# A change to a kernel

A Trainium2 kernel in raw Bass. Each change is traced through the code before it is run; then its result is given, and at the end why.

## The inputs

From the reference program:

~~~python
kernel_name = 'mk_decoder_postln_d1_seqx_r2_c735e5'
~~~

The reference program's inputs, by name, type and shape:

~~~text
x: float32 [16, 224, 512]
ctx_1024: float32 [16, 750, 512]
L0_attn_Wq: float32 [32, 32]
L0_attn_Wk: float32 [32, 32]
L0_attn_Wv: float32 [32, 32]
L0_attn_Wu: float32 [512, 512]
L0_attn_bu: float32 [512]
L0_xattn_Wq: float32 [512, 512]
L0_xattn_bq: float32 [512]
L0_xattn_Wk: float32 [512, 512]
L0_xattn_bk: float32 [512]
L0_xattn_Wv: float32 [512, 512]
L0_xattn_bv: float32 [512]
L0_ffn_wf: float32 [512, 512]
L0_ffn_uf: float32 [512, 512]
L0_ffn_bf: float32 [512]
L0_ffn_wi: float32 [512, 512]
L0_ffn_ui: float32 [512, 512]
L0_ffn_bi: float32 [512]
L0_ffn_wc: float32 [512, 512]
L0_ffn_uc: float32 [512, 512]
L0_ffn_bc: float32 [512]
L0_ffn_wo: float32 [512, 512]
L0_ffn_uo: float32 [512, 512]
L0_ffn_bo: float32 [512]
L0_ffn_in_c: float32 [512]
~~~

## The kernel

This version passes the check below. Parts that the changes do not touch are left out, as marked.

~~~python
from contextlib import ExitStack
import numpy as np
import concourse.bass as bass
from concourse import mybir
F32 = mybir.dt.float32
F32R = mybir.dt.float32r
BF16 = mybir.dt.bfloat16
ALU = mybir.AluOpType
ACT = mybir.ActivationFunctionType
AX = mybir.AxisListType
B, T, D = 16, 224, 512
H, C = 16, 32
TC = 2
R = T // TC
KC = D // 128
TX = 750
XC, XR = 6, 125
XH = TX // 2
G = 4
NG = H // G
NEG = -1.0e30
EPS = 1e-5
def wait(eng, sem, value):
    if not (isinstance(value, int) and value <= 0):
        eng.wait_ge(sem, value)
def within(n, end):
    return not isinstance(n, int) or 0 <= n < end
def load_weight(sp, buffer, landed, dram):
    sp.dma_start(buffer[:], dram.rearrange("(k p) e -> p k e", p=128)).then_inc(landed, 16)
def self_attention(nc, io, x1, raw, raw_in):
    with ExitStack() as ctx:
        def sb(name, shape, dt=F32):
            return ctx.enter_context(nc.sbuf_tensor("a_" + name, shape, dt))
        def sem(name):
            return ctx.enter_context(nc.semaphore("a_" + name))
        identity = sb("identity", [128, 128])
# ... lines 37 to 76 left out
        ps_s = ctx.enter_context(nc.psum_tensor("a_ps_s", [128, 3, 512], F32))
        ps_t = ctx.enter_context(nc.psum_tensor("a_ps_t", [128, 2, 512], F32))
        ps_w = ctx.enter_context(nc.psum_tensor("a_ps_w", [128, 512], F32))
        ps_y = ctx.enter_context(nc.psum_tensor("a_ps_y", [128, 2, 512], F32))
# ... lines 81 to 118 left out
        STEPS = B * NG
        def unit_bank(unit):
            return ps_t[0:R, int(unit > 0), 0:G * R].rearrange("p (h t) -> p h t", h=G)
        def transposed(pt0, pt1, g, unit):
            return (pt0[:, g % 2, :, R:T], pt1[:, g % 2, :, :], pt0[:, g % 2, :, 0:R])[unit]
# ... lines 124 to 145 left out
            def values(b, g):
                wait(sp, vl_done, NG * b + g - 3)
                sp.dma_start(v_raw[:, g, :, :], io["x"][b, :, 128 * g:128 * g + 128]
                             .rearrange("(c p) d -> p c d", p=R)).then_inc(v_in[g], 16)
            def residual_input(b):
                sp.dma_start(xres[:], io["x"][b].rearrange("(c p) d -> p c d", p=R)).then_inc(res_in, 16)
            def store(b):
                sp.wait_ge(xn_done, TC * (b + 1))
                sp.dma_start(x1[b].rearrange("(c p) d -> p c d", p=R), xn[:]).then_inc(stored, 16)
# ... lines 155 to 178 left out
        def _(pe):
# ... lines 180 to 252 left out
            PARTS = ((0, 3), (3, 8), (8, 2 + 3 * KC))
# ... lines 254 to 542 left out
def cross_attention(nc, io, x1, x2, raw, raw_in):
    with ExitStack() as ctx:
        def sb(name, shape, dt=F32):
            return ctx.enter_context(nc.sbuf_tensor("x_" + name, shape, dt))
        def sem(name):
            return ctx.enter_context(nc.semaphore("x_" + name))
        identity = sb("identity", [128, 128])
# ... lines 550 to 594 left out
        ps_s = ctx.enter_context(nc.psum_tensor("x_ps_s", [128, 4, 512], F32))
        ps_g = ctx.enter_context(nc.psum_tensor("x_ps_g", [128, 2, 512], F32))
        ps_h = ctx.enter_context(nc.psum_tensor("x_ps_h", [128, 2, 512], F32))
        bias_in = sem("bias_in")
        made = sem("made")
# ... lines 600 to 603 left out
        PREPARED = 2 * KC + 1
# ... lines 605 to 642 left out
        def pair(bank, k):
            return bank[:, k // 2, (k % 2) * T:(k % 2) * T + T]
        @block.sync
        def _(sp):
            def loads(b):
                wait(sp, x1b_done, b)
                wait(sp, x1t_done, b)
                wait(sp, rowbias_done, b)
                sp.dma_start(x1_raw[:], x1[b].rearrange("(c p) d -> p c d", p=R)).then_inc(x1_in, 16)
                wait(sp, ctl_done, KC * b)
                sp.dma_start(ct_raw[:], io["ct"][b].rearrange("(k p) t -> p k t", p=128)).then_inc(ct_in, 16)
                if within(b - 3, B):
                    store(b - 3)
                wait(sp, cxl_done, XC * b)
                sp.dma_start(cx_raw[:], io["cx"][b].rearrange("(c p) d -> p c d", p=XR)).then_inc(cx_in, 16)
            def store(b):
                sp.wait_ge(xn_done, TC * (b + 1))
                sp.dma_start(x2[b].rearrange("(c p) d -> p c d", p=R), xn[:]).then_inc(stored, 16)
            sp.dma_start(bv_all[:], io["xbv"].rearrange("(a d) -> a d", a=1).to_broadcast((R, D))).then_inc(bias_in, 16)
            with nc.allow_non_contiguous_dma(reason="biases by partition"):
                sp.dma_start(bq[:], io["xbq"].rearrange("(k p a) -> p k a", p=128, a=1)).then_inc(bias_in, 16)
                sp.dma_start(bk[:], io["xbk"].rearrange("(k p a) -> p k a", p=128, a=1)).then_inc(bias_in, 16)
            for b in range(3):
                loads(b)
            sp.wait_ge(prep_lo, PREPARED)
            for i, name in enumerate(("wf_t", "wi_t", "wc_t")):
                load_weight(sp, raw[i], raw_in[i], io[name])
            with sp.Fori(3, B) as b:
                loads(b)
            for b in range(B - 3, B):
                store(b)
            sp.wait_ge(stored, 16 * B)
# ... lines 675 to 757 left out
            def step(b):
                if within(b - 1, B):
                    p_turn(b - 1)
                if within(b, B):
                    zt(b)
                if within(b - 1, B):
                    ot(b - 1)
                if within(b, B):
                    s(b)
                if within(b + 1, B):
                    x1_turn(b + 1)
                if within(b - 1, B):
                    out(b - 1)
# ... lines 771 to 823 left out
            def step(b):
                if within(b - 1, B):
                    pth(b - 1)
                if within(b, B):
                    if not (isinstance(b, int) and b == 0):
                        cth(b)
                    zth(b)
                if within(b - 1, B):
                    oth(b - 1)
                if within(b, B):
                    cxh(b)
                    exp(b)
                if within(b + 1, B):
                    x1th(b + 1)
# ... lines 838 to 846 left out
        def _(dve):
# ... lines 848 to 861 left out
            def x1tl(b):
                wait(dve, x1th_done, b + 1)
                dve.tensor_tensor(x1t_lo[:, 0:2, :], ps_g[:, 0, 0:2 * T], x1t_hi[:, 0:2, :], ALU.subtract)
                dve.tensor_tensor(x1t_lo[:, 2:4, :], ps_g[:, 1, 0:2 * T], x1t_hi[:, 2:4, :], ALU.subtract).then_inc(x1tl_done, 1)
# ... lines 866 to 916 left out
            def inverse(b):
                wait(dve, exp_done, TC * (b + 1))
                wait(dve, r_done, TC * b)
                dve.reciprocal(rinv[:], rsum[:]).then_inc(rinv_done, 1)
            def norm(b):
                wait(dve, rstd_done, b + 1)
                wait(dve, stored, 16 * b)
                for c in range(TC):
                    dve.tensor_scalar(xn[:, c, :], r[:, c, :], mv[:, c, 0:1], rstd[:, c, :], ALU.subtract, ALU.mult)\
                       .then_inc(xn_done, 1)
            def step(b, odd):
                if within(b - 1, B):
                    ptl(b - 1)
                if within(b, B):
                    row_bias(b)
                if within(b - 2, B):
                    statistics(b - 2)
                if within(b, B):
                    ztl(b)
                if within(b - 2, B):
                    norm(b - 2)
                if within(b - 1, B):
                    otl(b - 1)
                if within(b, B):
                    row_max(b)
                if within(b + 1, B):
                    x1tl(b + 1)
                if within(b - 1, B):
                    residual(b - 1, 1 - odd)
                if within(b, B):
                    inverse(b)
# ... lines 948 to 956 left out
        def _(pool):
            pool.memset(identity[:], 1.0).then_inc(made, 1)
            pool.memset(mhalf[:], -0.5).then_inc(made, 1)
            pool.memset(ones[:], 1.0).then_inc(made, 1)
            pool.wait_ge(made, 3)
            pool.affine_select(out=identity[:], in_=identity[:], compare_op=ALU.is_equal, fill=0.0, base=0,
                               pattern=[[-1, 128]], channel_multiplier=1).then_inc(made, 1)
            pool.wait_ge(bias_in, 48)
            pool.memset(ct_hi[:, :, TX:TX + 2].bitcast(F32), 0.0).then_inc(pad_done, 1)
            pool.memset(ct_lo[:, :, TX:TX + 2].bitcast(F32), 0.0).then_inc(pad_done, 1)
            def residual_bias(b, odd):
                wait(pool, x1_in, 16 * (b + 1))
                wait(pool, r_done, TC * (b - 1))
                pool.tensor_tensor(x1b[:, odd, :, :], x1_raw[:], bv_all[:, :].rearrange("p (a d) -> p a d", a=1).to_broadcast((R, TC, D)),
                                   ALU.add).then_inc(x1b_done, 1)
            def ctl(b):
                for k in range(KC):
                    wait(pool, cth_done, KC * b + k + 1)
                    pool.tensor_tensor(ct_lo[:, k, 0:TX], ct_raw[:, k, :], ct_hi[:, k, 0:TX], ALU.subtract).then_inc(ctl_done, 1)
            def cxl(b):
                for j in range(XC):
                    wait(pool, cxh_done, XC * b + j + 1)
                    pool.tensor_tensor(cx_lo[:, j, :], cx_raw[:, j, :], cx_hi[:, j, :], ALU.subtract).then_inc(cxl_done, 1)
            def power(b):
                wait(pool, veps_done, b + 1)
                wait(pool, xn_done, TC * b)
                pool.tensor_tensor(rstd[:], veps[:], mhalf[:], ALU.pow).then_inc(rstd_done, 1)
            def step(b, odd):
                if within(b, B):
                    residual_bias(b, odd)
                    ctl(b)
                if within(b - 2, B):
                    power(b - 2)
                if within(b, B):
                    cxl(b)
            for b in range(4):
                step(b, b % 2)
            with pool.Fori(2, B // 2) as i:
                for odd in range(2):
                    step(2 * i + odd, odd)
            for b in range(B, B + 2):
                step(b, b % 2)
def feed_forward(nc, io, x2, out, raw, raw_in):
    with ExitStack() as ctx:
        c_hi = ctx.enter_context(nc.sbuf_tensor("f_c_hi", [128, KC, T], F32R))
        c_lo = ctx.enter_context(nc.sbuf_tensor("f_c_lo", [128, KC, T], F32R))
        identity = ctx.enter_context(nc.sbuf_tensor("f_identity", [128, 128], F32))
        wo, uo = (tuple(ctx.enter_context(nc.sbuf_tensor(f"f_{n}_{part}", [128, KC, D], F32R)) for part in ("hi", "lo"))
                  for n in ("wo", "uo"))
        recurrence(nc, io, x2, identity, c_hi, c_lo, wo, uo, raw, raw_in)
        output_gate(nc, io, x2, out, identity, c_hi, c_lo, wo, uo)
def recurrence(nc, io, x2, identity, c_hi, c_lo, wo, uo, raw, raw_in):
    GATES = ("f", "i", "c")
    HC = KC // 2
    with ExitStack() as ctx:
        def sb(name, shape, dt=F32):
            return ctx.enter_context(nc.sbuf_tensor("f_" + name, shape, dt))
        def sem(name):
            return ctx.enter_context(nc.semaphore("f_" + name))
        w = {n: (sb(n + "_hi", [128, KC, D], F32R), sb(n + "_lo", [128, KC, D], F32R))
             for n in ("wf", "wi", "wc", "uf", "ui", "uc")}
        plan = [(io[n + "_t"], *w[n]) for n in w] + [(io["uo_t"], *uo), (io["wo_t"], *wo)]
        bias = sb("bias", [128, 3, KC])
        bias_raw = sb("bias_raw", [128, 3, KC])
        c0 = sb("c0", [128, KC])
        x2_raw = sb("x2_raw", [R, TC, D])
        xt_hi = sb("xt_hi", [128, KC, T], F32R)
        xt_lo = sb("xt_lo", [128, KC, T], F32R)
        gate = sb("gate", [128, 3, KC, T])
        keep = sb("keep", [128, KC, T])
        fresh = sb("fresh", [128, KC, T])
        c = sb("c", [128, KC, T])
        ps_gate = ctx.enter_context(nc.psum_tensor("f_ps_gate", [128, 6, 512], F32))
        ps_x = ctx.enter_context(nc.psum_tensor("f_ps_x", [128, 2, 512], F32))
        made = sem("made")
        w_rounded = sem("w_rounded")
        w_split = sem("w_split")
        b_in = sem("b_in")
        bias_done = sem("bias_done")
        x2_in = sem("x2_in")
        xt_done = sem("xt_done")
        xth_done = sem("xth_done")
        xtl_done = sem("xtl_done")
        xpart_done = sem("xpart_done")
        gate_done = sem("gate_done")
        act_done = sem("act_done")
        c_start = sem("c_start")
        keep_done = sem("keep_done")
        fresh_done = sem("fresh_done")
        sum_done = sem("sum_done")
        c_done = sem("c_done")
        ch_done = sem("ch_done")
        cl_done = sem("cl_done")
        block = ctx.enter_context(nc.Block())
        def region(bank, k):
            return ps_gate[:, bank, k * T:k * T + T]
        @block.sync
        def _(sp):
            def load(b):
                wait(sp, xt_done, b)
                sp.dma_start(x2_raw[:], x2[b].rearrange("(c p) d -> p c d", p=R)).then_inc(x2_in, 16)
            load(0)
            with nc.allow_non_contiguous_dma(reason="biases by partition"):
                for j, n in enumerate(GATES):
                    sp.dma_start(bias_raw[:, j, :], io["b" + n].rearrange("(k p) -> p k", p=128)).then_inc(b_in, 16)
                sp.dma_start(c0[:], io["in_c"].rearrange("(k p) -> p k", p=128)).then_inc(b_in, 16)
            for i in range(3, len(plan)):
                sp.wait_ge(w_split, i - 2)
                load_weight(sp, raw[i % 3], raw_in[i % 3], plan[i][0])
            with sp.Fori(1, B) as b:
                load(b)
        @block.gpsimd
        def _(pool):
            pool.memset(identity[:], 1.0).then_inc(made, 1)
            pool.memset(keep[:], 0.0).then_inc(made, 1)
            pool.wait_ge(made, 2)
            pool.affine_select(out=identity[:], in_=identity[:], compare_op=ALU.is_equal, fill=0.0, base=0,
                               pattern=[[-1, 128]], channel_multiplier=1).then_inc(made, 1)
            for i in range(6, 8):
                _, hi, lo = plan[i]
                pool.wait_ge(raw_in[i % 3], 16 * (i // 3 + 2))
                pool.wait_ge(w_split, i)
                pool.tensor_copy(hi[:], raw[i % 3][:]).then_inc(w_rounded, 1)
                pool.wait_ge(w_rounded, i + 1)
                pool.tensor_tensor(lo[:], raw[i % 3][:], hi[:], ALU.subtract).then_inc(w_split, 1)
        @block.tensor
        def _(pe):
            pe.wait_ge(made, 3)
            def x_turn(b):
                wait(pe, x2_in, 16 * (b + 1))
                wait(pe, xtl_done, b)
                for k in range(KC):
                    for q in range(TC):
                        mm = pe.transpose(ps_x[:, k // 2, (k % 2) * T + q * R:(k % 2) * T + q * R + R],
                                          x2_raw[:, q, 128 * k:128 * k + 128], identity[0:R, 0:R])
                mm.then_inc(xt_done, 1)
            def x_part(b):
                wait(pe, xtl_done, b + 1)
                for half in range(2):
                    for j, n in enumerate(GATES):
                        bank = 3 * half + j
                        if isinstance(b, int) and b == 0 and half == 0:
                            pe.wait_ge(w_split, j + 1)
                        wait(pe, act_done, 6 * (b - 1) + bank + 1)
                        for k2 in range(HC):
                            i = 0
                            for wp, xp in ((0, xt_hi), (1, xt_hi), (0, xt_lo)):
                                for k in range(KC):
                                    m = HC * half + k2
                                    mm = pe.matmul(region(bank, k2), w["w" + n][wp][:, k, 128 * m:128 * m + 128], xp[:, k, :],
                                                   start=(k2 == 0 and i == 0), stop=False, skip_group_check=True)
                                    i += 1
                mm.then_inc(xpart_done, 1)
            def c_part(b):
                wait(pe, cl_done, 2 * (b + 1))
                for half in range(2):
                    for j, n in enumerate(GATES):
                        bank = 3 * half + j
                        if isinstance(b, int) and b == 0 and half == 0:
                            pe.wait_ge(w_split, 3 + j + 1)
                        for k2 in range(HC):
                            i = 0
                            for up, cp in ((0, c_hi), (1, c_hi), (0, c_lo)):
                                for k in range(KC):
                                    m = HC * half + k2
                                    mm = pe.matmul(region(bank, k2), w["u" + n][up][:, k, 128 * m:128 * m + 128], cp[:, k, :],
                                                   start=False, stop=(i == 3 * KC - 1), skip_group_check=True)
                                    i += 1
                        mm.then_inc(gate_done, 1)
            def step(b, more=True):
                x_part(b)
                if more:
                    x_turn(b + 1)
                c_part(b)
            x_turn(0)
            step(0)
            with pe.Fori(1, B - 1) as b:
                step(b)
            step(B - 1, more=False)
        @block.scalar
        def _(act):
            act.wait_ge(b_in, 64)
            act.activation(bias[:, 0:2, :], bias_raw[:, 0:2, :], ACT.Copy, scale=0.5).then_inc(bias_done, 1)
            act.activation(bias[:, 2, :], bias_raw[:, 2, :], ACT.Copy).then_inc(bias_done, 1)
            act.wait_ge(bias_done, 2)
            def xth(b):
                wait(act, xt_done, b + 1)
                wait(act, xpart_done, b)
                act.activation(xt_hi[:, 0:2, :], ps_x[:, 0, 0:2 * T], ACT.Copy)
                act.activation(xt_hi[:, 2:4, :], ps_x[:, 1, 0:2 * T], ACT.Copy).then_inc(xth_done, 1)
            def gates(b):
                for half in range(2):
                    for j in range(3):
                        wait(act, gate_done, 6 * b + 3 * half + j + 1)
                        wait(act, sum_done, 2 * (b - 1) + half + 1)
                        for k2 in range(HC):
                            m = HC * half + k2
                            a = act.activation(gate[:, j, m, :], region(3 * half + j, k2), ACT.Tanh, bias=bias[:, j, m:m + 1],
                                               scale=0.5 if j < 2 else 1.0)
                        a.then_inc(act_done, 1)
            def step(b, more=True):
                if more:
                    xth(b + 1)
                gates(b)
            for i in range(6):
                act.wait_ge(raw_in[i % 3], 16 * (i // 3 + 2))
                act.activation(plan[i][1][:], raw[i % 3][:], ACT.Copy).then_inc(w_rounded, 1)
                if i == 0:
                    xth(0)
            step(0)
            with act.Fori(1, B - 1) as b:
                step(b)
            step(B - 1, more=False)
        @block.vector
        def _(dve):
            def start():
                dve.wait_ge(b_in, 64)
                dve.wait_ge(made, 2)
                for k in range(KC):
                    dve.tensor_scalar(c[:, k, :], keep[:, k, :], c0[:, k:k + 1], None, ALU.add).then_inc(c_start, 1)
                dve.wait_ge(c_start, KC)
                dve.tensor_copy(c_hi[:], c[:]).then_inc(c_start, 1)
                dve.wait_ge(c_start, KC + 1)
                dve.tensor_tensor(c_lo[:], c[:], c_hi[:], ALU.subtract).then_inc(cl_done, 2)
            def xtl(b):
                wait(dve, xth_done, b + 1)
                dve.tensor_tensor(xt_lo[:, 0:2, :], ps_x[:, 0, 0:2 * T], xt_hi[:, 0:2, :], ALU.subtract)
                dve.tensor_tensor(xt_lo[:, 2:4, :], ps_x[:, 1, 0:2 * T], xt_hi[:, 2:4, :], ALU.subtract).then_inc(xtl_done, 1)
            def state(b):
                for half in range(2):
                    n = 2 * b + half
                    cols = slice(HC * half, HC * half + HC)
                    wait(dve, act_done, 6 * b + 3 * half + 1)
                    dve.scalar_tensor_tensor(out=keep[:, cols, :], in0=gate[:, 0, cols, :], scalar=1.0, in1=c[:, cols, :],
                                             op0=ALU.add, op1=ALU.mult).then_inc(keep_done, 1)
                    wait(dve, act_done, 6 * b + 3 * half + 3)
                    dve.scalar_tensor_tensor(out=fresh[:, cols, :], in0=gate[:, 1, cols, :], scalar=1.0, in1=gate[:, 2, cols, :],
                                             op0=ALU.add, op1=ALU.mult).then_inc(fresh_done, 1)
                    wait(dve, keep_done, n + 1)
                    wait(dve, fresh_done, n + 1)
                    dve.tensor_tensor(keep[:, cols, :], keep[:, cols, :], fresh[:, cols, :], ALU.add).then_inc(sum_done, 1)
                    wait(dve, sum_done, n + 1)
                    dve.tensor_scalar(c[:, cols, :], keep[:, cols, :], 0.5, None, ALU.mult).then_inc(c_done, 1)
                for half in range(2):
                    n = 2 * b + half
                    cols = slice(HC * half, HC * half + HC)
                    wait(dve, c_done, n + 1)
                    wait(dve, gate_done, 6 * (b + 1))
                    dve.tensor_copy(c_hi[:, cols, :], c[:, cols, :]).then_inc(ch_done, 1)
                    wait(dve, ch_done, n + 1)
                    dve.tensor_tensor(c_lo[:, cols, :], c[:, cols, :], c_hi[:, cols, :], ALU.subtract).then_inc(cl_done, 1)
            def step(b, more=True):
                if more:
                    xtl(b + 1)
                state(b)
            for i in range(6):
                dve.wait_ge(w_rounded, i + 1)
                dve.tensor_tensor(plan[i][2][:], raw[i % 3][:], plan[i][1][:], ALU.subtract).then_inc(w_split, 1)
                if i == 0:
                    xtl(0)
                if i == 1:
                    start()
            step(0)
            with dve.Fori(1, B - 1) as b:
                step(b)
            step(B - 1, more=False)
def output_gate(nc, io, x2, out, identity, c_hi, c_lo, wo, uo):
    SLOTS = 4
    with ExitStack() as ctx:
        def sb(name, shape, dt=F32):
            return ctx.enter_context(nc.sbuf_tensor("o_" + name, shape, dt))
        def sem(name):
            return ctx.enter_context(nc.semaphore("o_" + name))
# ... lines 1230 to 1232 left out
        x2_raw = sb("x2_raw", [R, SLOTS, TC, D])
        xt_hi = sb("xt_hi", [128, 2, KC, T], F32R)
        xt_lo = sb("xt_lo", [128, 2, KC, T], F32R)
        pre = sb("pre", [R, 2, TC, D])
# ... lines 1237 to 1243 left out
        ps_x = ctx.enter_context(nc.psum_tensor("o_ps_x", [128, 2, 2, 512], F32))
        ps_o = ctx.enter_context(nc.psum_tensor("o_ps_o", [128, 2, 2, 512], F32))
        made = sem("made")
        bo_in = sem("bo_in")
        x2_in = [sem(f"x2_in{i}") for i in range(SLOTS)]
        base_mm = sem("base_mm")
        base_done = sem("base_done")
        xt_done = sem("xt_done")
        xth_done = sem("xth_done")
        xtl_done = sem("xtl_done")
# ... lines 1254 to 1265 left out
        def _(sp):
            sp.dma_start(bo_all[:], io["bo"].rearrange("(a d) -> a d", a=1).to_broadcast((R, D))).then_inc(bo_in, 16)
            def load(n, u):
                wait(sp, r_done, n - SLOTS + 1)
                sp.dma_start(x2_raw[:, u, :, :], x2[n].rearrange("(c p) d -> p c d", p=R)).then_inc(x2_in[u], 16)
            def store(n, s):
                sp.wait_ge(y_done, n + 1)
                sp.dma_start(out[n].rearrange("(c p) d -> p c d", p=R), y[:, s, :, :]).then_inc(stored[s], 16)
            for u in range(SLOTS):
                load(u, u)
            with sp.Fori(1, B // SLOTS) as i:
                for u in range(SLOTS):
                    load(SLOTS * i + u, u)
                    store(SLOTS * (i - 1) + u, u % 2)
            for u in range(SLOTS):
                store(B - SLOTS + u, u % 2)
            for s in range(2):
                sp.wait_ge(stored[s], 16 * (B // 2))
        @block.tensor
        def _(pe):
            for q in range(TC):
                i = 0
                for cp, up in ((c_hi, 0), (c_hi, 1), (c_lo, 0)):
                    for k in range(KC):
                        mm = pe.matmul(ps_o[0:R, 0, q, :], cp[:, k, q * R:q * R + R], uo[up][:, k, :],
                                       start=(i == 0), stop=(i == 3 * KC - 1))
                        i += 1
            mm.then_inc(base_mm, 1)
            def turn(i, u):
                n, s = SLOTS * i + u, u % 2
                if not within(n, B):
                    return
                wait(pe, x2_in[u % SLOTS], 16 * (i + u // SLOTS + 1))
                wait(pe, xtl_done, n - 1)
                for k in range(KC):
                    for q in range(TC):
                        mm = pe.transpose(ps_x[:, s, k // 2, (k % 2) * T + q * R:(k % 2) * T + q * R + R],
                                          x2_raw[:, u % SLOTS, q, 128 * k:128 * k + 128], identity[0:R, 0:R])
                mm.then_inc(xt_done, 1)
            def product(i, u):
                n, s = SLOTS * i + u, u % 2
                wait(pe, xtl_done, n + 1)
                wait(pe, pre_done, n - 1)
                if s == 0:
                    pe.wait_ge(base_done, 1)
                for q in range(TC):
                    j = 0
                    for xp, wp in ((xt_hi, 0), (xt_hi, 1), (xt_lo, 0)):
                        for k in range(KC):
                            mm = pe.matmul(ps_o[0:R, s, q, :], xp[:, s, k, q * R:q * R + R], wo[wp][:, k, :],
                                           start=(j == 0), stop=(j == 3 * KC - 1))
                            j += 1
                mm.then_inc(o_done, 1)
            turn(0, 0)
            def steps(i):
                for u in range(SLOTS):
                    turn(i, u + 1)
                    product(i, u)
            steps(0)
            with pe.Fori(1, B // SLOTS - 1) as i:
                steps(i)
            steps(B // SLOTS - 1)
        @block.scalar
        def _(act):
            def xth(n, u):
                if not within(n, B):
                    return
                wait(act, xt_done, n + 1)
                wait(act, o_done, n - 1)
                for k in range(2):
                    a = act.activation(xt_hi[:, u % 2, 2 * k:2 * k + 2, :], ps_x[:, u % 2, k, 0:2 * T], ACT.Copy)
                a.then_inc(xth_done, 1)
            def tanh(n, u):
                if not within(n, B):
                    return
                wait(act, pre_done, n + 1)
                wait(act, r_done, n - 1)
                act.activation(h[:, u % 2, :, :], pre[:, u % 2, :, :], ACT.Tanh).then_inc(h_done, 1)
            xth(0, 0)
            def steps(i):
                for u in range(SLOTS):
                    xth(SLOTS * i + u + 1, u + 1)
                    tanh(SLOTS * i + u, u)
            steps(0)
            with act.Fori(1, B // SLOTS - 1) as i:
                steps(i)
            steps(B // SLOTS - 1)
# ... lines 1353 to 1359 left out
            def xtl(n, u):
                if not within(n, B):
                    return
                s = u % 2
                wait(dve, xth_done, n + 1)
                for k in range(2):
                    v = dve.tensor_tensor(xt_lo[:, s, 2 * k:2 * k + 2, :], ps_x[:, s, k, 0:2 * T], xt_hi[:, s, 2 * k:2 * k + 2, :],
                                          ALU.subtract)
                v.then_inc(xtl_done, 1)
# ... lines 1369 to 1413 left out
        def _(pool):
            pool.memset(mhalf[:], -0.5).then_inc(made, 1)
            pool.wait_ge(made, 1)
            def residual(n, u):
                wait(pool, h_done, n + 1)
                wait(pool, y_done, n - 1)
                pool.tensor_tensor(r[:, u % 2, :, :], h[:, u % 2, :, :], x2_raw[:, u, :, :], ALU.add).then_inc(r_done, 1)
            def power(n, u):
                wait(pool, veps_done, n + 1)
                wait(pool, y_done, n - 1)
                pool.tensor_tensor(rstd[:, u % 2, :, :], veps[:, u % 2, :, :], mhalf[:], ALU.pow).then_inc(rstd_done, 1)
            def steps(i):
                for u in range(SLOTS):
                    residual(SLOTS * i + u, u)
                    power(SLOTS * i + u, u)
            steps(0)
            with pool.Fori(1, B // SLOTS) as i:
                steps(i)
def decoder(nc, io, out):
    x1 = nc.dram_tensor("x1_scratch", (B, T, D), F32, kind="Internal").ap()
    x2 = nc.dram_tensor("x2_scratch", (B, T, D), F32, kind="Internal").ap()
    with ExitStack() as ctx:
        raw = [ctx.enter_context(nc.sbuf_tensor(f"w_raw{i}", [128, KC, D], F32)) for i in range(3)]
        raw_in = [ctx.enter_context(nc.semaphore(f"w_raw_in{i}")) for i in range(3)]
# ... lines 1438 to 1440 left out
def kernel(**inputs):
# ... lines 1442 to 1467 left out
    arrays, io = {}, {}
    for name, array in laid_out.items():
        arrays["in_" + name] = np.ascontiguousarray(array)
        io[name] = nc.dram_tensor("in_" + name, array.shape, F32, kind="ExternalInput").ap()
    out = nc.dram_tensor("out", (B, T, D), F32, kind="ExternalOutput").ap()
# ... lines 1473 to 1476 left out
~~~

## The check

Each version is built for the chip and then run in the instruction-level simulator with its race detector on. The run must end, and the outputs must be finite and agree with the reference within bounds. A version can fail by a data race, a semaphore race, a deadlock, NaN or inf, wrong values, a read of memory that it has not written, or a refusal by the build. The simulator fills memory that was never written with NaN and refuses most reads of bytes that still belong to an earlier tile. The race detector takes semaphore waits and drains, with what follows from them, as order. Queue order serves between TensorE's matmuls and transposes, except in the row-tile case below; on another engine it does not order a compute instruction's write after an earlier compute instruction's read, whatever the distance. It also counts as data races, when nothing orders them, two engines on one PSUM bank and 32-partition quadrant, reads included; two matmuls from different row tiles of one tiling mode into one bank and quadrant; and two Pool instructions in which different Q7 cores both read or both write the same 16 partitions, the cores being counted from each operand's start partition. A wait on an engine's compute instruction covers its earlier compute instructions. Most reads of SBUF or PSUM bytes last written under another tensor's name are refused, padding included.

## Change 1, to the kernel above

~~~diff
--- before.py
+++ after.py
@@ -1001,225 +1001,293 @@
         c_hi = ctx.enter_context(nc.sbuf_tensor("f_c_hi", [128, KC, T], F32R))
         c_lo = ctx.enter_context(nc.sbuf_tensor("f_c_lo", [128, KC, T], F32R))
         identity = ctx.enter_context(nc.sbuf_tensor("f_identity", [128, 128], F32))
-        wo, uo = (tuple(ctx.enter_context(nc.sbuf_tensor(f"f_{n}_{part}", [128, KC, D], F32R)) for part in ("hi", "lo"))
-                  for n in ("wo", "uo"))
-        recurrence(nc, io, x2, identity, c_hi, c_lo, wo, uo, raw, raw_in)
-        output_gate(nc, io, x2, out, identity, c_hi, c_lo, wo, uo)
-def recurrence(nc, io, x2, identity, c_hi, c_lo, wo, uo, raw, raw_in):
+        wf, wi = (tuple(ctx.enter_context(nc.sbuf_tensor(f"f_{n}_{part}", [128, KC, D], F32R)) for part in ("hi", "lo"))
+                  for n in ("wf", "wi"))
+        recurrence(nc, io, x2, identity, c_hi, c_lo, wf, wi, raw, raw_in)
+        output_gate(nc, io, x2, out, identity, c_hi, c_lo, wi, wf)
+def recurrence(nc, io, x2, identity, c_hi, c_lo, wf, wi, raw, raw_in):
     GATES = ("f", "i", "c")
     HC = KC // 2
+    TILES = 3 * KC
     with ExitStack() as ctx:
         def sb(name, shape, dt=F32):
             return ctx.enter_context(nc.sbuf_tensor("f_" + name, shape, dt))
         def sem(name):
             return ctx.enter_context(nc.semaphore("f_" + name))
-        w = {n: (sb(n + "_hi", [128, KC, D], F32R), sb(n + "_lo", [128, KC, D], F32R))
-             for n in ("wf", "wi", "wc", "uf", "ui", "uc")}
-        plan = [(io[n + "_t"], *w[n]) for n in w] + [(io["uo_t"], *uo), (io["wo_t"], *wo)]
+        w = {"wf": wf, "wi": wi}
+        w |= {n: (sb(n + "_hi", [128, KC, D], F32R), sb(n + "_lo", [128, KC, D], F32R)) for n in ("wc", "uf", "ui", "uc")}
+        plan = [(io[n + "_t"], *w[n]) for n in ("wf", "wi", "wc", "uf", "ui", "uc")] + [(io["uo_t"], *wf), (io["wo_t"], *wi)]
         bias = sb("bias", [128, 3, KC])
-        bias_raw = sb("bias_raw", [128, 3, KC])
         c0 = sb("c0", [128, KC])
-        x2_raw = sb("x2_raw", [R, TC, D])
-        xt_hi = sb("xt_hi", [128, KC, T], F32R)
-        xt_lo = sb("xt_lo", [128, KC, T], F32R)
+        x2_raw = sb("x2_raw", [R, 2, TC, D])
+        xt_hi = sb("xt_hi", [128, KC, 2, T], F32R)
+        xt_lo = sb("xt_lo", [128, KC, 2, T], F32R)
+        xg_early = sb("xg_early", [128, 2, 3, HC, 2, T])
+        xg_late = sb("xg_late", [128, 3, HC, 2, T])
         gate = sb("gate", [128, 3, KC, T])
-        keep = sb("keep", [128, KC, T])
+        state = sb("state", [128, KC, T])
+        kept = sb("kept", [128, KC, T])
         fresh = sb("fresh", [128, KC, T])
-        c = sb("c", [128, KC, T])
         ps_gate = ctx.enter_context(nc.psum_tensor("f_ps_gate", [128, 6, 512], F32))
         ps_x = ctx.enter_context(nc.psum_tensor("f_ps_x", [128, 2, 512], F32))
         made = sem("made")
         w_rounded = sem("w_rounded")
         w_split = sem("w_split")
         b_in = sem("b_in")
-        bias_done = sem("bias_done")
-        x2_in = sem("x2_in")
+        x2_in = [sem(f"x2_in{i}") for i in range(2)]
         xt_done = sem("xt_done")
         xth_done = sem("xth_done")
         xtl_done = sem("xtl_done")
         xpart_done = sem("xpart_done")
+        xg_done = sem("xg_done")
         gate_done = sem("gate_done")
+        add_done = sem("add_done")
         act_done = sem("act_done")
         c_start = sem("c_start")
-        keep_done = sem("keep_done")
+        kept_done = sem("kept_done")
         fresh_done = sem("fresh_done")
-        sum_done = sem("sum_done")
-        c_done = sem("c_done")
+        state_done = sem("state_done")
         ch_done = sem("ch_done")
         cl_done = sem("cl_done")
         block = ctx.enter_context(nc.Block())
         def region(bank, k):
             return ps_gate[:, bank, k * T:k * T + T]
+        def pre(odd_pair, half, j):
+            return xg_late[:, j] if half else xg_early[:, odd_pair, j]
         @block.sync
         def _(sp):
-            def load(b):
-                wait(sp, xt_done, b)
-                sp.dma_start(x2_raw[:], x2[b].rearrange("(c p) d -> p c d", p=R)).then_inc(x2_in, 16)
-            load(0)
+            def load(b, a):
+                if not within(b, B):
+                    return
+                wait(sp, xt_done, b - 1)
+                sp.dma_start(x2_raw[:, a, :, :], x2[b].rearrange("(c p) d -> p c d", p=R)).then_inc(x2_in[a], 16)
+            load(0, 0)
+            load(1, 1)
             with nc.allow_non_contiguous_dma(reason="biases by partition"):
                 for j, n in enumerate(GATES):
-                    sp.dma_start(bias_raw[:, j, :], io["b" + n].rearrange("(k p) -> p k", p=128)).then_inc(b_in, 16)
+                    sp.dma_start(bias[:, j, :], io["b" + n].rearrange("(k p) -> p k", p=128)).then_inc(b_in, 16)
                 sp.dma_start(c0[:], io["in_c"].rearrange("(k p) -> p k", p=128)).then_inc(b_in, 16)
             for i in range(3, len(plan)):
                 sp.wait_ge(w_split, i - 2)
                 load_weight(sp, raw[i % 3], raw_in[i % 3], plan[i][0])
-            with sp.Fori(1, B) as b:
-                load(b)
+            with sp.Fori(1, B // 2) as i:
+                for a in range(2):
+                    load(2 * i + a, a)
         @block.gpsimd
         def _(pool):
             pool.memset(identity[:], 1.0).then_inc(made, 1)
-            pool.memset(keep[:], 0.0).then_inc(made, 1)
+            pool.memset(state[:], 0.0).then_inc(made, 1)
             pool.wait_ge(made, 2)
             pool.affine_select(out=identity[:], in_=identity[:], compare_op=ALU.is_equal, fill=0.0, base=0,
                                pattern=[[-1, 128]], channel_multiplier=1).then_inc(made, 1)
+            pool.wait_ge(xpart_done, TILES * (B // 2))
             for i in range(6, 8):
                 _, hi, lo = plan[i]
                 pool.wait_ge(raw_in[i % 3], 16 * (i // 3 + 2))
-                pool.wait_ge(w_split, i)
                 pool.tensor_copy(hi[:], raw[i % 3][:]).then_inc(w_rounded, 1)
                 pool.wait_ge(w_rounded, i + 1)
                 pool.tensor_tensor(lo[:], raw[i % 3][:], hi[:], ALU.subtract).then_inc(w_split, 1)
         @block.tensor
         def _(pe):
             pe.wait_ge(made, 3)
-            def x_turn(b):
-                wait(pe, x2_in, 16 * (b + 1))
-                wait(pe, xtl_done, b)
+            def x_turn(b, a):
+                if not within(b, B):
+                    return
+                wait(pe, x2_in[a], 8 * (b - a) + 16)
+                if a == 0:
+                    wait(pe, xg_done, (TILES // 2) * b)
+                else:
+                    wait(pe, xtl_done, b)
                 for k in range(KC):
                     for q in range(TC):
                         mm = pe.transpose(ps_x[:, k // 2, (k % 2) * T + q * R:(k % 2) * T + q * R + R],
-                                          x2_raw[:, q, 128 * k:128 * k + 128], identity[0:R, 0:R])
+                                          x2_raw[:, a, q, 128 * k:128 * k + 128], identity[0:R, 0:R])
                 mm.then_inc(xt_done, 1)
-            def x_part(b):
-                wait(pe, xtl_done, b + 1)
+            def x_part(pair, half):
+                if not within(pair, B // 2):
+                    return
+                wait(pe, xtl_done, 2 * pair + 2)
+                for j, n in enumerate(GATES):
+                    if isinstance(pair, int) and pair == 0 and half == 0:
+                        pe.wait_ge(w_split, j + 1)
+                    for k2 in range(HC):
+                        t = 6 * half + 2 * j + k2
+                        m = slice(128 * (HC * half + k2), 128 * (HC * half + k2) + 128)
+                        if t >= 2:
+                            wait(pe, xg_done, TILES * pair + t - 1)
+                        i = 0
+                        for wp, xp in ((0, xt_hi), (1, xt_hi), (0, xt_lo)):
+                            for k in range(KC):
+                                mm = pe.matmul(ps_x[:, t % 2, 0:2 * T], w["w" + n][wp][:, k, m], xp[:, k, :, :],
+                                               start=(i == 0), stop=(i == 3 * KC - 1))
+                                i += 1
+                        mm.then_inc(xpart_done, 1)
+            def c_part(b, half):
+                wait(pe, cl_done, 2 * (b + 1))
+                for j, n in enumerate(GATES):
+                    bank = 3 * half + j
+                    if isinstance(b, int) and b == 0 and half == 0:
+                        pe.wait_ge(w_split, 3 + j + 1)
+                    wait(pe, add_done, 6 * (b - 1) + bank + 1)
+                    for k2 in range(HC):
+                        i = 0
+                        m = slice(128 * (HC * half + k2), 128 * (HC * half + k2) + 128)
+                        for up, cp in ((0, c_hi), (1, c_hi), (0, c_lo)):
+                            for k in range(KC):
+                                mm = pe.matmul(region(bank, k2), w["u" + n][up][:, k, m], cp[:, k, :],
+                                               start=(k2 == 0 and i == 0), stop=(i == 3 * KC - 1), skip_group_check=True)
+                                i += 1
+                    mm.then_inc(gate_done, 1)
+            def pair_steps(i):
+                c_part(2 * i, 0)
+                x_turn(2 * i + 3, 1)
+                c_part(2 * i, 1)
+                x_part(i + 1, 0)
                 for half in range(2):
-                    for j, n in enumerate(GATES):
-                        bank = 3 * half + j
-                        if isinstance(b, int) and b == 0 and half == 0:
-                            pe.wait_ge(w_split, j + 1)
-                        wait(pe, act_done, 6 * (b - 1) + bank + 1)
-                        for k2 in range(HC):
-                            i = 0
-                            for wp, xp in ((0, xt_hi), (1, xt_hi), (0, xt_lo)):
-                                for k in range(KC):
-                                    m = HC * half + k2
-                                    mm = pe.matmul(region(bank, k2), w["w" + n][wp][:, k, 128 * m:128 * m + 128], xp[:, k, :],
-                                                   start=(k2 == 0 and i == 0), stop=False, skip_group_check=True)
-                                    i += 1
-                mm.then_inc(xpart_done, 1)
-            def c_part(b):
-                wait(pe, cl_done, 2 * (b + 1))
-                for half in range(2):
-                    for j, n in enumerate(GATES):
-                        bank = 3 * half + j
-                        if isinstance(b, int) and b == 0 and half == 0:
-                            pe.wait_ge(w_split, 3 + j + 1)
-                        for k2 in range(HC):
-                            i = 0
-                            for up, cp in ((0, c_hi), (1, c_hi), (0, c_lo)):
-                                for k in range(KC):
-                                    m = HC * half + k2
-                                    mm = pe.matmul(region(bank, k2), w["u" + n][up][:, k, 128 * m:128 * m + 128], cp[:, k, :],
-                                                   start=False, stop=(i == 3 * KC - 1), skip_group_check=True)
-                                    i += 1
-                        mm.then_inc(gate_done, 1)
-            def step(b, more=True):
-                x_part(b)
-                if more:
-                    x_turn(b + 1)
-                c_part(b)
-            x_turn(0)
-            step(0)
-            with pe.Fori(1, B - 1) as b:
-                step(b)
-            step(B - 1, more=False)
+                    c_part(2 * i + 1, half)
+                x_part(i + 1, 1)
+                x_turn(2 * i + 4, 0)
+            x_turn(0, 0)
+            x_turn(1, 1)
+            for half in range(2):
+                x_part(0, half)
+            x_turn(2, 0)
+            pair_steps(0)
+            with pe.Fori(1, B // 2 - 2) as i:
+                pair_steps(i)
+            for i in range(B // 2 - 2, B // 2):
+                pair_steps(i)
         @block.scalar
         def _(act):
             act.wait_ge(b_in, 64)
-            act.activation(bias[:, 0:2, :], bias_raw[:, 0:2, :], ACT.Copy, scale=0.5).then_inc(bias_done, 1)
-            act.activation(bias[:, 2, :], bias_raw[:, 2, :], ACT.Copy).then_inc(bias_done, 1)
-            act.wait_ge(bias_done, 2)
-            def xth(b):
+            def xth(b, a):
+                if not within(b, B):
+                    return
                 wait(act, xt_done, b + 1)
-                wait(act, xpart_done, b)
-                act.activation(xt_hi[:, 0:2, :], ps_x[:, 0, 0:2 * T], ACT.Copy)
-                act.activation(xt_hi[:, 2:4, :], ps_x[:, 1, 0:2 * T], ACT.Copy).then_inc(xth_done, 1)
-            def gates(b):
+                wait(act, xpart_done, (TILES // 2) * (b - a))
+                act.activation(xt_hi[:, 0:2, a, :], ps_x[:, 0, 0:2 * T].rearrange("p (k t) -> p k t", k=2), ACT.Copy)
+                act.activation(xt_hi[:, 2:4, a, :], ps_x[:, 1, 0:2 * T].rearrange("p (k t) -> p k t", k=2), ACT.Copy).then_inc(xth_done, 1)
+            def x_gates(pair, odd_pair, half):
+                if not within(pair, B // 2):
+                    return
+                if half == 1:
+                    wait(act, add_done, 12 * pair)
+                else:
+                    wait(act, add_done, 12 * (pair - 1))
+                for j in range(3):
+                    for k2 in range(HC):
+                        t = 6 * half + 2 * j + k2
+                        m = HC * half + k2
+                        wait(act, xpart_done, TILES * pair + t + 1)
+                        act.activation(pre(odd_pair, half, j)[:, k2, :, :], ps_x[:, t % 2, 0:2 * T].rearrange("p (a t) -> p a t", a=2),
+                                       ACT.Identity, bias=bias[:, j, m:m + 1]).then_inc(xg_done, 1)
+            def gates(b, half):
+                cols = slice(HC * half, HC * half + HC)
+                for j in range(3):
+                    wait(act, add_done, 6 * b + 3 * half + j + 1)
+                    act.activation(gate[:, j, cols, :], gate[:, j, cols, :], ACT.Tanh, scale=0.5 if j < 2 else 1.0).then_inc(act_done, 1)
+            def pair_steps(i, odd_pair):
+                gates(2 * i, 0)
+                xth(2 * i + 3, 1)
+                gates(2 * i, 1)
+                x_gates(i + 1, 1 - odd_pair, 0)
                 for half in range(2):
-                    for j in range(3):
-                        wait(act, gate_done, 6 * b + 3 * half + j + 1)
-                        wait(act, sum_done, 2 * (b - 1) + half + 1)
-                        for k2 in range(HC):
-                            m = HC * half + k2
-                            a = act.activation(gate[:, j, m, :], region(3 * half + j, k2), ACT.Tanh, bias=bias[:, j, m:m + 1],
-                                               scale=0.5 if j < 2 else 1.0)
-                        a.then_inc(act_done, 1)
-            def step(b, more=True):
-                if more:
-                    xth(b + 1)
-                gates(b)
+                    gates(2 * i + 1, half)
+                x_gates(i + 1, 1 - odd_pair, 1)
+                xth(2 * i + 4, 0)
             for i in range(6):
                 act.wait_ge(raw_in[i % 3], 16 * (i // 3 + 2))
                 act.activation(plan[i][1][:], raw[i % 3][:], ACT.Copy).then_inc(w_rounded, 1)
                 if i == 0:
-                    xth(0)
-            step(0)
-            with act.Fori(1, B - 1) as b:
-                step(b)
-            step(B - 1, more=False)
+                    xth(0, 0)
+                    xth(1, 1)
+            for half in range(2):
+                x_gates(0, 0, half)
+            xth(2, 0)
+            for i in range(2):
+                pair_steps(i, i)
+            with act.Fori(1, B // 4 - 1) as i:
+                for odd_pair in range(2):
+                    pair_steps(2 * i + odd_pair, odd_pair)
+            for i in range(B // 2 - 2, B // 2):
+                pair_steps(i, i % 2)
         @block.vector
         def _(dve):
             def start():
                 dve.wait_ge(b_in, 64)
                 dve.wait_ge(made, 2)
                 for k in range(KC):
-                    dve.tensor_scalar(c[:, k, :], keep[:, k, :], c0[:, k:k + 1], None, ALU.add).then_inc(c_start, 1)
+                    dve.tensor_scalar(state[:, k, :], state[:, k, :], c0[:, k:k + 1], 2.0, ALU.add, ALU.mult).then_inc(c_start, 1)
                 dve.wait_ge(c_start, KC)
-                dve.tensor_copy(c_hi[:], c[:]).then_inc(c_start, 1)
+                dve.tensor_scalar(c_hi[:], state[:], 0.5, None, ALU.mult).then_inc(c_start, 1)
                 dve.wait_ge(c_start, KC + 1)
-                dve.tensor_tensor(c_lo[:], c[:], c_hi[:], ALU.subtract).then_inc(cl_done, 2)
-            def xtl(b):
+                dve.scalar_tensor_tensor(out=c_lo[:], in0=state[:], scalar=0.5, in1=c_hi[:], op0=ALU.mult,
+                                         op1=ALU.subtract).then_inc(cl_done, 2)
+            def xtl(b, a):
+                if not within(b, B):
+                    return
                 wait(dve, xth_done, b + 1)
-                dve.tensor_tensor(xt_lo[:, 0:2, :], ps_x[:, 0, 0:2 * T], xt_hi[:, 0:2, :], ALU.subtract)
-                dve.tensor_tensor(xt_lo[:, 2:4, :], ps_x[:, 1, 0:2 * T], xt_hi[:, 2:4, :], ALU.subtract).then_inc(xtl_done, 1)
-            def state(b):
+                for k in (0, 2):
+                    v = dve.tensor_tensor(xt_lo[:, k:k + 2, a, :], ps_x[:, k // 2, 0:2 * T].rearrange("p (k t) -> p k t", k=2),
+                                          xt_hi[:, k:k + 2, a, :], ALU.subtract)
+                v.then_inc(xtl_done, 1)
+            def add(b, odd_pair, a, half, j):
+                cols = slice(HC * half, HC * half + HC)
+                bank = 3 * half + j
+                wait(dve, gate_done, 6 * b + bank + 1)
+                wait(dve, xg_done, 6 * (b - a) + 6 * half + 2 * j + 2)
+                dve.tensor_tensor(gate[:, j, cols, :], ps_gate[:, bank, 0:2 * T].rearrange("p (k t) -> p k t", k=2),
+                                  pre(odd_pair, half, j)[:, :, a, :], ALU.add).then_inc(add_done, 1)
+            def cell(b, odd_pair, a, half):
+                n = 2 * b + half
+                cols = slice(HC * half, HC * half + HC)
+                for j in range(3):
+                    add(b, odd_pair, a, half, j)
+                wait(dve, act_done, 6 * b + 3 * half + 1)
+                dve.scalar_tensor_tensor(out=kept[:, cols, :], in0=gate[:, 0, cols, :], scalar=1.0, in1=state[:, cols, :],
+                                         op0=ALU.add, op1=ALU.mult).then_inc(kept_done, 1)
+                wait(dve, act_done, 6 * b + 3 * half + 3)
+                dve.scalar_tensor_tensor(out=fresh[:, cols, :], in0=gate[:, 1, cols, :], scalar=1.0, in1=gate[:, 2, cols, :],
+                                         op0=ALU.add, op1=ALU.mult).then_inc(fresh_done, 1)
+                wait(dve, kept_done, n + 1)
+                wait(dve, fresh_done, n + 1)
+                dve.scalar_tensor_tensor(out=state[:, cols, :], in0=kept[:, cols, :], scalar=0.5, in1=fresh[:, cols, :],
+                                         op0=ALU.mult, op1=ALU.add).then_inc(state_done, 1)
+            def split(b):
                 for half in range(2):
                     n = 2 * b + half
                     cols = slice(HC * half, HC * half + HC)
-                    wait(dve, act_done, 6 * b + 3 * half + 1)
-                    dve.scalar_tensor_tensor(out=keep[:, cols, :], in0=gate[:, 0, cols, :], scalar=1.0, in1=c[:, cols, :],
-                                             op0=ALU.add, op1=ALU.mult).then_inc(keep_done, 1)
-                    wait(dve, act_done, 6 * b + 3 * half + 3)
-                    dve.scalar_tensor_tensor(out=fresh[:, cols, :], in0=gate[:, 1, cols, :], scalar=1.0, in1=gate[:, 2, cols, :],
-                                             op0=ALU.add, op1=ALU.mult).then_inc(fresh_done, 1)
-                    wait(dve, keep_done, n + 1)
-                    wait(dve, fresh_done, n + 1)
-                    dve.tensor_tensor(keep[:, cols, :], keep[:, cols, :], fresh[:, cols, :], ALU.add).then_inc(sum_done, 1)
-                    wait(dve, sum_done, n + 1)
-                    dve.tensor_scalar(c[:, cols, :], keep[:, cols, :], 0.5, None, ALU.mult).then_inc(c_done, 1)
-                for half in range(2):
-                    n = 2 * b + half
-                    cols = slice(HC * half, HC * half + HC)
-                    wait(dve, c_done, n + 1)
+                    wait(dve, state_done, n + 1)
                     wait(dve, gate_done, 6 * (b + 1))
-                    dve.tensor_copy(c_hi[:, cols, :], c[:, cols, :]).then_inc(ch_done, 1)
+                    dve.tensor_scalar(c_hi[:, cols, :], state[:, cols, :], 0.5, None, ALU.mult).then_inc(ch_done, 1)
                     wait(dve, ch_done, n + 1)
-                    dve.tensor_tensor(c_lo[:, cols, :], c[:, cols, :], c_hi[:, cols, :], ALU.subtract).then_inc(cl_done, 1)
-            def step(b, more=True):
-                if more:
-                    xtl(b + 1)
-                state(b)
+                    dve.scalar_tensor_tensor(out=c_lo[:, cols, :], in0=state[:, cols, :], scalar=0.5, in1=c_hi[:, cols, :],
+                                             op0=ALU.mult, op1=ALU.subtract).then_inc(cl_done, 1)
+            def pair_steps(i, odd_pair):
+                cell(2 * i, odd_pair, 0, 0)
+                xtl(2 * i + 3, 1)
+                cell(2 * i, odd_pair, 0, 1)
+                split(2 * i)
+                cell(2 * i + 1, odd_pair, 1, 0)
+                cell(2 * i + 1, odd_pair, 1, 1)
+                split(2 * i + 1)
+                xtl(2 * i + 4, 0)
             for i in range(6):
                 dve.wait_ge(w_rounded, i + 1)
                 dve.tensor_tensor(plan[i][2][:], raw[i % 3][:], plan[i][1][:], ALU.subtract).then_inc(w_split, 1)
                 if i == 0:
-                    xtl(0)
+                    xtl(0, 0)
+                    xtl(1, 1)
                 if i == 1:
                     start()
-            step(0)
-            with dve.Fori(1, B - 1) as b:
-                step(b)
-            step(B - 1, more=False)
+            xtl(2, 0)
+            for i in range(2):
+                pair_steps(i, i)
+            with dve.Fori(1, B // 4 - 1) as i:
+                for odd_pair in range(2):
+                    pair_steps(2 * i + odd_pair, odd_pair)
+            for i in range(B // 2 - 2, B // 2):
+                pair_steps(i, i % 2)
 def output_gate(nc, io, x2, out, identity, c_hi, c_lo, wo, uo):
     SLOTS = 4
     with ExitStack() as ctx:
~~~

### Trace

1. The diff in order.
 - `feed_forward`: the outer weights become `wf, wi`; `output_gate` receives `wi, wf` as `wo, uo`.
 - `recurrence` buffers: `plan[6]` and `plan[7]` target `wf` and `wi`. `x2_raw`, `xt_hi`, `xt_lo` gain a batch-pair axis. `xg_early`, `xg_late`, `state`, `kept` are new; `bias_raw`, `keep`, `c` go.
 - sync: two-slot loads, per-slot `x2_in`, DMA straight into `bias`.
 - gpsimd: a wait on `xpart_done` replaces the one on `w_split`.
 - tensor: x products go through `ps_x` by pair; `ps_gate` holds only c products.
 - scalar: `x_gates` evacuates `ps_x` with the bias; tanh in place on `gate`.
 - vector: `add`, `cell`, `split` on a state holding 2c.

2. Space. A weight half is 4·512·4 = 8192 bytes per partition.
 - c_hi and c_lo 7168, identity 512, wf and wi 32768, raw 24576, the other weights 65536.
 - x2_raw 8192, xt 14336, xg_early 21504, xg_late 10752, gate 10752, state, kept and fresh 10752.
 - bias and c0 64.
 The sum is 206912. The Trainium skill gives about 208 KiB usable, 212992, so about 6080 bytes remain. PSUM is 6 + 2 = 8 banks.

3. Can the Pool engine overwrite `wf` too early? It runs `pool.wait_ge(xpart_done, TILES * (B // 2))` = 96, the last tile of `x_part(7, 1)`. The tensor engine waited for `w_split` 1..3 before the first x products, so the ACT write and DVE read of `wf` and `wi` lie behind it. Before that tile, `c_part(0, 0)` waited for `w_split` 6, so all six ACT increments of `w_rounded` precede Pool's seventh. The sync waits on `w_split` (at most 5) precede the loads of x2[2] and later, which `x_part(7, 1)` needs. So dropping `pool.wait_ge(w_split, i)` leaves no ambiguous count. `plan[6]` is uo into wf, `plan[7]` is wo into wi, matching the swapped call.

4. Loads. `load(b, a)` waits `xt_done` b-1: load 2 waits 1, load 3 waits 2, load 15 waits 14, the turn that read the same slot. The turn waits `8 * (b - a) + 16`: b = 0 gives 16, b = 2 gives 32, b = 3 gives 32, b = 15 gives 128, the eighth load of slot 1. One load per semaphore is in flight.

5. Is `ps_x` overwritten before evacuation? The order is turns 0, 1, x_part(0), turn 2, then turn 2i+3, x_part(i+1, 0), x_part(i+1, 1), turn 2i+4.
 - Turn 1 waits `xtl_done` 1; turn 3 waits 3; both DVE reads are behind that, and `xth_done` puts ACT's reads earlier.
 - Tiles 0 and 1 wait `xtl_done` 2·pair+2. Tile 2 waits `xg_done` 12·pair+1, tile 6 waits 12·pair+5, tile 11 waits 12·pair+10: the same bank's previous tile each time.
 - Turn 2 waits `xg_done` 12, turn 4 waits 24, turn 14 waits 84.
 ACT reads tile t after `xpart_done` 12·pair+t+1, when the tensor engine writes only the other bank. No bank is shared.

6. `xt_hi` slot reuse: `xth(2, 0)` and `xth(3, 1)` wait `xpart_done` 12, `xth(4, 0)` 24, `xth(15, 1)` 84. All earlier products have finished, and DVE's `xt_lo` write waits `xth_done`. The 448 columns of `xp[:, k, :, :]` are contiguous and fit one bank of 512.

7. `xg` buffers. `x_gates(pair, ·, 0)` waits `add_done` 12(pair-1), the adds of pair-2, which last used that `odd_pair` half. Half 1 waits 12·pair for the single `xg_late`. Parity on ACT: pair 0 uses 0, `pair_steps(0, 0)` fills pair 1 in 1; the loop covers pairs 2..5 and the tail 6 and 7. DVE reads pair i at i % 2. The `add` wait 6(b-a)+6·half+2j+2 is 2 at b = 0, 14 at b = 2 and 3, and 96 at b = 15, half 1, j = 2.

8. `ps_gate`: bank rewrite waits `add_done` 6(b-1)+bank+1, the sole DVE reader. `start=(k2 == 0 and i == 0)` clears the bank's bits; the k2 = 1 region then overwrites on its first matmul and accumulates after, as the Trainium skill describes for disjoint columns.

9. DVE write-after-read on its own queue.
 - `gate` written by the next batch's `add`: earlier reads by `kept` and `fresh` are covered by `wait(dve, fresh_done, n + 1)`.
 - `state` rewritten while `split` of the previous batch still reads it for `c_lo`? DVE has no direct wait on `cl_done`. However `add(b)` waits `gate_done` from `c_part(b)`, and that waited `cl_done` 2(b+1), start plus all splits to b-1. Ordered.
 - `kept` and `fresh`: their reader is covered by `state_done` waited in `split`.
 - `c_hi`: `gate_done` 6(b+1) ends the matmul reads and covers the old `c_lo` read through the same chain.
 ACT's in-place tanh waits `add_done`; DVE uses wait `act_done` +1 and +3.

10. Circular wait? In pair i:
 - c_part(2i, 0) feeds cell half 0 and ACT gates; then turn 2i+3, xth, xtl; c_part(2i, 1) follows without needing xtl.
 - x_part(i+1, 0) needs xtl 2i+4, which DVE issues after cell half 0, and `x_gates`, which follows gates(2i, 1), already fed.
 - c_part(2i+1) needs split(2i), which of the tensor engine's work needs nothing after c_part(2i).
 - x_part(i+1, 1) needs `x_gates` half 1, whose 12(i+1) adds are fed by c_part(2i+1).
 At start, xtl(0), xth(1), xtl(1) sit after weight 0 on both engines, and weight loads follow both x2 loads. Pair 7 skips out-of-range work on all engines.

11. Arithmetic and first writers. `start` makes state = 2·c0 from the memset zeros, after `made` 2 and `b_in` 64. kept = (tanh f + 1)·2c, and 0.5·kept + fresh = 2c_new. `c_hi` rounds 0.5·state and `c_lo` takes the rest. Bias is added unscaled, and then 0.5 multiplies the sum for f and i: the old value. Each DVE `add` has one PSUM input. `bias` is filled by DMA before ACT's `b_in` 64.

12. Forecast: no fault was found. The riskiest accesses are the `state` rewrite after the `c_lo` read, closed by `wait(pe, cl_done, 2 * (b + 1))` through `gate_done`, and the reuse of `wf`, closed by the `xpart_done` wait of 96. Residual doubt lies with space and builder handling of operand views; the version is expected to pass.

Verdict before the run: it passes the check (chance of passing: 84 in 100).

### Result

The version passed the check. It also gave the right result on a Trainium2 chip.

## Why change 1 passed

A near version deadlocked:

~~~text
DeadlockException: Deadlock detected!
simulate(): machine quiescent with 17 timeline(s) still parked — deadlock:
  core 0 I-10496: parked on SemWait { wait: SyncWait { sync_type: semaphore, id: 201, ant_name: Some("f_gate_done"), wait_mode: sem_ge_imm, wait_value: Some(85), wait_reg: None }, receive_overhead_ns: 11 }
  core 0 I-10591: parked on SemWait { wait: SyncWait { sync_type: semaphore, id: 97, ant_name: Some("barrier_Pool_Activation_PE_DVE_SP_release"), wait_mode: sem_ge_imm, wait_value: Some(1), wait_reg: None }, receive_overhead_ns: 0 }
[cut]
~~~

From that version to this one:

~~~diff
--- before.py
+++ after.py
@@ -1154,7 +1154,8 @@
             x_turn(2, 0)
             pair_steps(0)
-            with pe.Fori(1, B // 2 - 1) as i:
+            with pe.Fori(1, B // 2 - 2) as i:
                 pair_steps(i)
-            pair_steps(B // 2 - 1)
+            for i in range(B // 2 - 2, B // 2):
+                pair_steps(i)
         @block.scalar
         def _(act):
~~~

The change could most easily have broken at the end of the tensor engine's loop. `pair_steps(i)` works ahead, ending in `x_turn(2 * i + 4, 0)`. Its guard `if not within(b, B): return` acts only on a Python integer, since `within` returns True for a loop variable.

The near version ran `with pe.Fori(1, B // 2 - 1) as i:`, so i reached 6 inside the loop. There `x_turn(16, 0)` was not dropped. It waits for `x2_in[0]` to reach 8·16 + 16 = 144, but slot 0 gets eight loads, 128 in all. The tensor engine stopped before `c_part(14, 0)`, leaving `gate_done` at 6·14 = 84.

The message shows a wait on `f_gate_done` for 85, which is `add` at b = 14, half 0, j = 0: 6·14 + 0 + 1. The message does not show the tensor engine's own parked wait, so that link comes from the code.

This version has `pe.Fori(1, B // 2 - 2)`, so the last looped turn is 2·5 + 4 = 14. Pairs 6 and 7 are unrolled by `for i in range(B // 2 - 2, B // 2):`, where i is an integer and turn 16 is skipped. The rule comes from the code.

The trace in hindsight. The forecast was right. Step 10 decided it, since the near failure was a deadlock, but it says only "Pair 7 skips out-of-range work". The first out-of-range call is pair 6's `x_turn(16, 0)`, and the step neither states that `within` passes loop variables nor works out the tensor engine's loop range, 1 to 5. Step 7 does so for the scalar loop: pairs 2 to 5, then 6 and 7. The space sum (206912, leaving 6080) and the waits in steps 4 to 9 recount correctly. The result settles the doubts of step 12 about space and operand views. The space sum rests partly on `decoder`, which is partly left out.

To carry over. When a loop body works ahead and its range guard acts only on Python integers, compute the largest index each call reaches at the last looped trip, and check that every trip going past the end is unrolled.
